# Pool and Vector instructions of the layernorm statistics and of the causal mask, with new constant and cell tiles

A Trainium2 kernel in raw Bass, reviewed for correctness before it was run.

## The reference

~~~python
import numpy as np
import jax
import jax.numpy as jnp
def _softmax(x, axis=-1):
    return jax.nn.softmax(x, axis=axis)
def _gelu(x):
    return jax.nn.gelu(x, approximate=True)
def _silu(x):
    return jax.nn.silu(x)
def _sigmoid(x):
    return jax.nn.sigmoid(x)
def _layernorm(x, axis=-1, eps=1e-05):
    m = jnp.mean(x, axis=axis, keepdims=True)
    v = jnp.var(x, axis=axis, keepdims=True)
    return (x - m) / jnp.sqrt(v + eps)
def _scatter_add(tgt, idx, src, axis=0):
    return tgt.at[idx].add(src)
def _segment_sum(src, seg, n):
    return jax.ops.segment_sum(src, seg, n)
kernel_name = 'mk_xattn_ffn_d2_seqx_r8_54e696'
def setup_inputs(seed: int=0):
    np.random.seed(seed)
    _w = jnp.asarray
    def _rec_inputs():
        import jax
        import jax.numpy as jnp
        _rk = jax.random.key(seed)
        x = -0.0002928 + 1 * jax.random.normal(jax.random.fold_in(_rk, 1), (32, 128, 128), jnp.float32)
        _lenS = 128 - jax.random.randint(jax.random.fold_in(_rk, 7), (32,), 0, max(1, 128 // 4) + 1, jnp.int32)
        _lenS2 = 128 - jax.random.randint(jax.random.fold_in(_rk, 8), (32,), 0, max(1, 128 // 4) + 1, jnp.int32)
        _ctx_1024P = jax.random.normal(jax.random.fold_in(_rk, 11), (32, 16, 128), jnp.float32)
        _ctx_1024c = jax.random.dirichlet(jax.random.fold_in(_rk, 511), 0.3 * jnp.ones((16,), jnp.float32), (32, 128))
        _ctx_1024t = jnp.einsum('bsk,bkd->bsd', _ctx_1024c, _ctx_1024P)
        _ctx_1024t = _ctx_1024t * jax.lax.rsqrt(jnp.mean(jnp.square(_ctx_1024t)) + 1e-12) * 0.953939
        ctx_1024 = -1.39393e-06 + 0.999914 * (_ctx_1024t + 0.3 * jax.random.normal(jax.random.fold_in(_rk, 611), (32, 128, 128), jnp.float32))
        return (x, ctx_1024)
    x, ctx_1024 = _rec_inputs()
    def _L0_xattn_setup():
        import jax, jax.numpy as jnp
        import numpy as np
        D_MODEL = 128
        N_HEAD = 16
        N_D = D_MODEL // N_HEAD
        key = jax.random.key(seed)
        ks = jax.random.split(key, 11)
        B, T, D = (2, 256, D_MODEL)
        s = 1.0 / np.sqrt(D)
        return {'q': jax.random.normal(ks[0], (B, T, D), jnp.float32), 'k': jax.random.normal(ks[1], (B, T, D), jnp.float32), 'v': jax.random.normal(ks[2], (B, T, D), jnp.float32), 'w_q': jax.random.normal(ks[3], (D, D), jnp.float32) * s, 'b_q': jax.random.normal(ks[4], (D,), jnp.float32) * 0.01, 'w_k': jax.random.normal(ks[5], (D, D), jnp.float32) * s, 'b_k': jax.random.normal(ks[6], (D,), jnp.float32) * 0.01, 'w_v': jax.random.normal(ks[7], (D, D), jnp.float32) * s, 'b_v': jax.random.normal(ks[8], (D,), jnp.float32) * 0.01, 'w_o': jax.random.normal(ks[9], (D, D), jnp.float32) * s, 'b_o': jax.random.normal(ks[10], (D,), jnp.float32) * 0.01}
    _L0_xattn_all = _L0_xattn_setup()
    _L0_xattn_in = {k: v for k, v in _L0_xattn_all.items() if k in ('w_q', 'b_q', 'w_k', 'b_k', 'w_v', 'b_v', 'w_o', 'b_o')}
    del _L0_xattn_all
    def _L0_ffn_setup():
        import jax, jax.numpy as jnp
        import numpy as np
        B, S, H, E = (2, 1024, 128, 8)
        SCALE = 0.5
        key = jax.random.key(seed)
        k1, k2 = jax.random.split(key)
        x = jax.random.normal(k1, (B, S, H), dtype=jnp.float32)
        gate_w = jax.random.normal(k2, (E, H), dtype=jnp.float32) * 0.02
        coeff = SCALE * (1.0 + 0.05 * jnp.arange(E, dtype=jnp.float32))
        expert_w = coeff[:, None, None] * jnp.eye(H, dtype=jnp.float32)
        return {'x': x, 'gate_w': gate_w, 'expert_w': expert_w}
    _L0_ffn_all = _L0_ffn_setup()
    _L0_ffn_in = {k: v for k, v in _L0_ffn_all.items() if k in ('gate_w', 'expert_w')}
    del _L0_ffn_all
    def _L1_xattn_setup():
        import jax, jax.numpy as jnp
        import numpy as np
        HIDDEN = 128
        HEADS = 16
        HEAD_DIM = HIDDEN // HEADS
        key = jax.random.key(seed)
        ks = jax.random.split(key, 11)
        B, T, D = (2, 256, HIDDEN)
        s = 1.0 / np.sqrt(D)
        return {'query': jax.random.normal(ks[0], (B, T, D), jnp.float32), 'key': jax.random.normal(ks[1], (B, T, D), jnp.float32), 'value': jax.random.normal(ks[2], (B, T, D), jnp.float32), 'Wq': jax.random.normal(ks[3], (D, D), jnp.float32) * s, 'bq': jnp.zeros((D,), jnp.float32), 'Wk': jax.random.normal(ks[4], (D, D), jnp.float32) * s, 'bk': jnp.zeros((D,), jnp.float32), 'Wv': jax.random.normal(ks[5], (D, D), jnp.float32) * s, 'bv': jnp.zeros((D,), jnp.float32), 'Wo': jax.random.normal(ks[6], (D, D), jnp.float32) * s, 'bo': jnp.zeros((D,), jnp.float32)}
    _L1_xattn_all = _L1_xattn_setup()
    _L1_xattn_in = {k: v for k, v in _L1_xattn_all.items() if k in ('Wq', 'bq', 'Wk', 'bk', 'Wv', 'bv', 'Wo', 'bo')}
    del _L1_xattn_all
    def _L1_ffn_setup():
        import jax, jax.numpy as jnp
        import numpy as np
        NUM_EXPERTS = 8
        TOP_K = 2
        B, T, D, F = (4, 256, 128, 352)
        key = jax.random.key(seed)
        ks = jax.random.split(key, 5)
        return {'x': jax.random.normal(ks[0], (B, T, D), dtype=jnp.float32), 'router_w': jax.random.normal(ks[1], (D, NUM_EXPERTS), dtype=jnp.float32) * 0.02, 'gate_proj': jax.random.normal(ks[2], (NUM_EXPERTS, D, F), dtype=jnp.float32) * 0.02, 'up_proj': jax.random.normal(ks[3], (NUM_EXPERTS, D, F), dtype=jnp.float32) * 0.02, 'down_proj': jax.random.normal(ks[4], (NUM_EXPERTS, F, D), dtype=jnp.float32) * 0.02}
    _L1_ffn_all = _L1_ffn_setup()
    _L1_ffn_in = {k: v for k, v in _L1_ffn_all.items() if k in ('router_w', 'gate_proj', 'up_proj', 'down_proj')}
    del _L1_ffn_all
    return {'x': x, 'ctx_1024': ctx_1024, 'L0_xattn_w_q': _L0_xattn_in['w_q'], 'L0_xattn_b_q': _L0_xattn_in['b_q'], 'L0_xattn_w_k': _L0_xattn_in['w_k'], 'L0_xattn_b_k': _L0_xattn_in['b_k'], 'L0_xattn_w_v': _L0_xattn_in['w_v'], 'L0_xattn_b_v': _L0_xattn_in['b_v'], 'L0_xattn_w_o': _L0_xattn_in['w_o'], 'L0_xattn_b_o': _L0_xattn_in['b_o'], 'L0_ffn_gate_w': _L0_ffn_in['gate_w'], 'L0_ffn_expert_w': _L0_ffn_in['expert_w'], 'L1_xattn_Wq': _L1_xattn_in['Wq'], 'L1_xattn_bq': _L1_xattn_in['bq'], 'L1_xattn_Wk': _L1_xattn_in['Wk'], 'L1_xattn_bk': _L1_xattn_in['bk'], 'L1_xattn_Wv': _L1_xattn_in['Wv'], 'L1_xattn_bv': _L1_xattn_in['bv'], 'L1_xattn_Wo': _L1_xattn_in['Wo'], 'L1_xattn_bo': _L1_xattn_in['bo'], 'L1_ffn_router_w': _L1_ffn_in['router_w'], 'L1_ffn_gate_proj': _L1_ffn_in['gate_proj'], 'L1_ffn_up_proj': _L1_ffn_in['up_proj'], 'L1_ffn_down_proj': _L1_ffn_in['down_proj']}
def reference(x, ctx_1024, L0_xattn_w_q, L0_xattn_b_q, L0_xattn_w_k, L0_xattn_b_k, L0_xattn_w_v, L0_xattn_b_v, L0_xattn_w_o, L0_xattn_b_o, L0_ffn_gate_w, L0_ffn_expert_w, L1_xattn_Wq, L1_xattn_bq, L1_xattn_Wk, L1_xattn_bk, L1_xattn_Wv, L1_xattn_bv, L1_xattn_Wo, L1_xattn_bo, L1_ffn_router_w, L1_ffn_gate_proj, L1_ffn_up_proj, L1_ffn_down_proj):
    import jax
    import jax.numpy as jnp
    def _L0_xattn_ref(q, k, v, w_q, b_q, w_k, b_k, w_v, b_v, w_o, b_o):
        import jax, jax.numpy as jnp
        import numpy as np
        D_MODEL = 128
        N_HEAD = 16
        N_D = D_MODEL // N_HEAD
        B, T, D = q.shape
        H, Dh = (N_HEAD, N_D)
        qp = q @ w_q.T + b_q
        kp = k @ w_k.T + b_k
        vp = v @ w_v.T + b_v
        qh = qp.reshape(B, T, H, Dh).transpose(0, 2, 1, 3)
        kh = kp.reshape(B, T, H, Dh).transpose(0, 2, 1, 3)
        vh = vp.reshape(B, T, H, Dh).transpose(0, 2, 1, 3)
        scale = 1.0 / jnp.sqrt(jnp.asarray(Dh, qh.dtype))
        score = jnp.einsum('bhqd,bhkd->bhqk', qh, kh) * scale
        attn = jax.nn.softmax(score, axis=-1)
        out = jnp.einsum('bhqk,bhkd->bhqd', attn, vh)
        out = out.transpose(0, 2, 1, 3).reshape(B, T, D)
        return out @ w_o.T + b_o
    def _L0_ffn_ref(x, gate_w, expert_w):
        import jax, jax.numpy as jnp
        import numpy as np
        B, S, H, E = (2, 1024, 128, 8)
        SCALE = 0.5
        scores = jnp.einsum('bsh,eh->bse', x, gate_w)
        chosen = jnp.argmax(scores, axis=-1)
        onehot = jax.nn.one_hot(chosen, gate_w.shape[0], dtype=x.dtype)
        expert_out = jnp.einsum('bsh,efh->bsef', x, expert_w)
        return x + jnp.einsum('bsef,bse->bsf', expert_out, onehot)
    def _L1_xattn_ref(query, key, value, Wq, bq, Wk, bk, Wv, bv, Wo, bo):
        import jax, jax.numpy as jnp
        import numpy as np
        HIDDEN = 128
        HEADS = 16
        HEAD_DIM = HIDDEN // HEADS
        B, Tq, D = query.shape
        Tk = key.shape[1]
        H, Hd = (HEADS, HEAD_DIM)
        Q = (query @ Wq + bq).reshape(B, Tq, H, Hd).transpose(0, 2, 1, 3)
        K = (key @ Wk + bk).reshape(B, Tk, H, Hd).transpose(0, 2, 1, 3)
        V = (value @ Wv + bv).reshape(B, Tk, H, Hd).transpose(0, 2, 1, 3)
        scale = jnp.sqrt(jnp.asarray(Hd, Q.dtype))
        scores = jnp.einsum('bhqd,bhkd->bhqk', Q, K) / scale
        causal = jnp.triu(jnp.ones((Tq, Tk), bool), k=1)
        scores = jnp.where(causal[None, None], jnp.asarray(-jnp.inf, scores.dtype), scores)
        attn = jax.nn.softmax(scores, axis=-1)
        out = jnp.einsum('bhqk,bhkd->bhqd', attn, V)
        out = out.transpose(0, 2, 1, 3).reshape(B, Tq, D)
        return out @ Wo + bo
    def _L1_ffn_ref(x, router_w, gate_proj, up_proj, down_proj):
        import jax, jax.numpy as jnp
        import numpy as np
        NUM_EXPERTS = 8
        TOP_K = 2
        B, T, D, F = (4, 256, 128, 352)
        scores = jnp.einsum('btd,de->bte', x, router_w).astype(jnp.float32)
        probs = jax.nn.softmax(scores, axis=-1)
        routing_weights, routing_idx = jax.lax.top_k(probs, TOP_K)
        routing_weights = (routing_weights / jnp.sum(routing_weights, axis=-1, keepdims=True)).astype(x.dtype)
        one_hot = jax.nn.one_hot(routing_idx, NUM_EXPERTS, dtype=x.dtype)
        expert_w = jnp.einsum('btke,btk->bte', one_hot, routing_weights)
        dispatched = jnp.einsum('btd,btke->bted', x, one_hot)
        gate = jnp.einsum('bted,edf->btef', dispatched, gate_proj)
        up = jnp.einsum('bted,edf->btef', dispatched, up_proj)
        acts = jax.nn.silu(gate) * up
        expert_out = jnp.einsum('btef,efd->bted', acts, down_proj)
        return jnp.einsum('bted,bte->btd', expert_out, expert_w)
    x = x + _L0_xattn_ref(_layernorm(x, axis=-1), ctx_1024, ctx_1024, L0_xattn_w_q, L0_xattn_b_q, L0_xattn_w_k, L0_xattn_b_k, L0_xattn_w_v, L0_xattn_b_v, L0_xattn_w_o, L0_xattn_b_o)
    x = x + _L0_ffn_ref(_layernorm(x, axis=-1), L0_ffn_gate_w, L0_ffn_expert_w)
    x = x + _L1_xattn_ref(_layernorm(x, axis=-1), ctx_1024, ctx_1024, L1_xattn_Wq, L1_xattn_bq, L1_xattn_Wk, L1_xattn_bk, L1_xattn_Wv, L1_xattn_bv, L1_xattn_Wo, L1_xattn_bo)
    x = x + _L1_ffn_ref(_layernorm(x, axis=-1), L1_ffn_router_w, L1_ffn_gate_proj, L1_ffn_up_proj, L1_ffn_down_proj)
    return x
_drawn_inputs = setup_inputs
def setup_inputs(seed=0):
    import zlib
    import numpy as np
    out = dict(_drawn_inputs(seed))
    spreads = {'L1_xattn_bq': (0.0, 0.8),
     'L1_xattn_bk': (0.0, 0.8),
     'L1_xattn_bv': (0.0, 0.1),
     'L1_xattn_bo': (0.0, 0.1)}
    factors = {'L0_xattn_b_q': 8.0,
     'L0_xattn_b_k': 8.0,
     'L0_xattn_b_v': 5.698,
     'L0_xattn_b_o': 5.574,
     'L0_ffn_gate_w': 2.702,
     'L1_ffn_router_w': 8.0,
     'L1_ffn_gate_proj': 8.0,
     'L1_ffn_up_proj': 8.0,
     'L1_ffn_down_proj': 8.0}
    for name, (base, spread) in spreads.items():
        noise = np.random.default_rng([zlib.crc32(name.encode()), seed]).standard_normal(out[name].shape)
        drawn = base * np.exp(spread * noise) if base else spread * noise
        out[name] = jnp.asarray(drawn.astype(out[name].dtype))
    for name, factor in factors.items():
        out[name] = (out[name] * factor).astype(out[name].dtype)
    return out
~~~

## The kernel before

This version passed the check below.

Parts that the change does not touch are left out, as marked.

~~~python
from contextlib import ExitStack
import concourse.bass as bass
from concourse import mybir
ALU = mybir.AluOpType
ACT = mybir.ActivationFunctionType
AX_X = mybir.AxisListType.X
F32 = mybir.dt.float32
BF16 = mybir.dt.bfloat16
B = 32
T = 128
D = 128
H = 16
DH = D // H
G = 4
NG = B // G
GT = G * T
VW = DH + 1
Q_PARTS = (0, 0, 0, 1, 1, 2)
K_PARTS = (0, 1, 2, 0, 1, 0)
PROD = DH * len(Q_PARTS)
ROWS = PROD + 2
C4 = 4
NC = H // C4
E = 8
F = 352
FCH = ((0, 128), (128, 128), (256, 96))
NEG = -1e30
EPS = 1e-5
# ... lines 29 to 48 left out
    body(Group(0, 0))
    body(Group(0, 1))
    with eng.Fori(1, NG // 2) as i:
        body(Group(i, 0))
        body(Group(i, 1))
def middle_groups(eng, body):
    with eng.Fori(0, NG // 2 - 1) as i:
        body(Group(i, 1))
        body(Group(i + 1, 0))
FIRST, LAST = Group(0, 0), Group(NG // 2 - 1, 1)
def build(nc, a, out):
    ctx = ExitStack()
    in_use = []
    def sem(name):
        in_use.append(nc.alloc_semaphore(name=name))
        return in_use[-1]
    def clear_semaphores():
        nc.clear_and_free_semaphores(in_use)
        nc.all_engine_barrier()
        in_use.clear()
    def scratch(name, shape, dt):
        return nc.dram_tensor(name, shape, dt, kind="Internal").ap()
    with ctx:
        def sb(name, shape, dt=F32, to=ctx):
            return to.enter_context(nc.sbuf_tensor(name, shape, dt))
        bank = [ctx.enter_context(nc.psum_tensor(f"bank{i}", [128, 512], F32)) for i in range(8)]
        q_parts = scratch("q_parts", (3, D, B * T), BF16)
        k_parts = scratch("k_parts", (2, 3, D, B * T), BF16)
        v_ones = scratch("v_ones", (2, B, T, H * VW), F32)
        x_attn0 = scratch("x_attn0", (B, T, D), F32)
        x_ffn0 = scratch("x_ffn0", (B, T, D), F32)
        x_attn1 = scratch("x_attn1", (B, T, D), F32)
        ident = sb("ident", [128, 128])
        ident4 = sb("ident4", [128, 4, 128], BF16)
        future = sb("future", [128, 128], BF16)
        wq = [sb(f"wq{l}", [128, D]) for l in range(2)]
        wk = [sb(f"wk{l}", [128, D]) for l in range(2)]
        wv = [sb(f"wv{l}", [128, D]) for l in range(2)]
        wo = [sb(f"wo{l}", [128, D]) for l in range(2)]
        bq = [sb(f"bq{l}", [128, 1]) for l in range(2)]
        bk = [sb(f"bk{l}", [128, 1]) for l in range(2)]
        bv = [sb(f"bv{l}", [128, D]) for l in range(2)]
        bo = [sb(f"bo{l}", [128, D]) for l in range(2)]
        expert0_w = sb("expert0_w", [128, E, D])
        gate0_w = sb("gate0_w", [128, E])
        minus_half = sb("minus_half", [128, G])
        rank = sb("expert_rank", [128, G, E])
        rank = sb("rank", [128, G, E])
        def prepare():
            loaded, zeroed, ones_set = sem("p_loaded"), sem("p_zeroed"), sem("p_ones")
            turned, kept, made = sem("p_turned"), sem("p_kept"), sem("p_made")
            with ExitStack() as own, nc.Block() as block:
                w_raw = [sb(f"w_raw{i}", [128, D], to=own) for i in range(4)]
                e_raw = sb("e_raw", [128, E, D], to=own)
                g_raw = sb("g_raw", [E, D], to=own)
                loads = [(w_raw[i][:], a[n]) for i, n in enumerate(
                    ("L0_xattn_w_q", "L0_xattn_w_k", "L0_xattn_w_v", "L0_xattn_w_o"))]
                loads += [(g_raw[:], a["L0_ffn_gate_w"]),
                          (e_raw[:], a["L0_ffn_expert_w"].rearrange("e f h -> f e h")),
                          (wq[1][:], a["L1_xattn_Wq"]), (wk[1][:], a["L1_xattn_Wk"]),
                          (wv[1][:], a["L1_xattn_Wv"]), (wo[1][:], a["L1_xattn_Wo"])]
                for l, pre in enumerate(("L0_xattn_b_", "L1_xattn_b")):
                    loads += [(bq[l][:], a[pre + "q"].unsqueeze(1)), (bk[l][:], a[pre + "k"].unsqueeze(1)),
                              (bv[l][:], a[pre + "v"].partition_broadcast(128)),
                              (bo[l][:], a[pre + "o"].partition_broadcast(128))]
                @block.sync
                def _(sp):
                    for to, src in loads:
                        sp.dma_start(to, src).then_inc(loaded, 16)
                    sp.wait_ge(loaded, 16 * len(loads))
                @block.gpsimd
                def _(pool):
                    pool.memset(ident[:], 0.0).then_inc(zeroed, 1)
                    pool.memset(ident4[:], 0.0).then_inc(zeroed, 1)
                    pool.memset(future[:], 0.0).then_inc(zeroed, 1)
                    pool.memset(minus_half[:], -0.5).then_inc(made, 1)
                    for e in range(E):
                        pool.memset(rank[:, :, e], float(E - e))
                    pool.wait_ge(zeroed, 3)
                    pool.affine_select(out=ident[:], in_=ident[:], compare_op=ALU.not_equal, fill=1.0, base=0,
                                       pattern=[[-1, 128]], channel_multiplier=1).then_inc(made, 1)
                    pool.affine_select(out=ident4[:], in_=ident4[:], compare_op=ALU.not_equal, fill=1.0, base=0,
                                       pattern=[[0, 4], [-1, 128]], channel_multiplier=1).then_inc(made, 1)
                    pool.affine_select(out=future[:], in_=future[:], compare_op=ALU.is_ge, fill=NEG, base=0,
                                       pattern=[[1, 128]], channel_multiplier=-1).then_inc(made, 1)
                @block.tensor
                def _(pe):
                    pe.wait_ge(loaded, 16 * len(loads))
                    pe.wait_ge(made, 4)
                    for i in range(4):
                        pe.transpose(bank[0][:, i * D:(i + 1) * D], w_raw[i][:], ident[:])
                    for e in range(E):
                        pe.transpose(bank[1 + e // 4][:, e % 4 * D:(e % 4 + 1) * D], e_raw[:, e, :], ident[:])
                    pe.transpose(bank[3][:, 0:E], g_raw[:], ident[0:E, 0:E]).then_inc(turned, 1)
                @block.vector
                def _(dve):
                    dve.wait_ge(turned, 1)
                    for i, w in enumerate((wq, wk, wv, wo)):
                        dve.tensor_copy(w[0][:], bank[0][:, i * D:(i + 1) * D])
                    for c in range(2):
                        dve.tensor_copy(expert0_w[:, 4 * c:4 * c + 4, :], bank[1 + c][:].rearrange("p (e d) -> p e d", e=4))
                    dve.tensor_copy(gate0_w[:], bank[3][:, 0:E]).then_inc(kept, 1)
        def layernorm_dve(dve, src, stats, mv, xn, rstd, s_in, n_in, s_stats, s_mv, s_rstd, s_xn, n):
            wait(dve, s_in, n_in)
            for t in range(G):
                last = dve.bn_stats(stats[:, t, :], src[:, t, :])
            last.then_inc(s_stats, 1)
            wait(dve, s_stats, n + 1)
            for t in range(G):
                last = dve.bn_aggr(mv[:, t, :], stats[:, t, :])
            last.then_inc(s_mv, 1)
            wait(dve, s_rstd, n + 1)
            for t in range(G):
                last = dve.tensor_scalar(xn[:, t, :], src[:, t, :], mv[:, t, 0:1], rstd[:, t:t + 1],
                                         ALU.subtract, ALU.mult)
            last.then_inc(s_xn, 1)
        def rstd_pool(pool, mv, veps, rstd, s_mv, s_veps, s_rstd, n):
            wait(pool, s_mv, n + 1)
            pool.tensor_scalar(veps[:], mv[:, :, 1], EPS, None, ALU.add).then_inc(s_veps, 1)
            wait(pool, s_veps, n + 1)
            pool.tensor_tensor(rstd[:], veps[:], minus_half[:], ALU.pow).then_inc(s_rstd, 1)
        def project_keys_values():
            ctx_in, turned, kept = [sem(f"kv_ctx{p}") for p in range(2)], sem("kv_turned"), sem("kv_kept")
            k_ps, v_ps = sem("kv_k_ps"), sem("kv_v_ps")
            part0, rest0, part1, part2 = sem("kv_part0"), sem("kv_rest0"), sem("kv_part1"), sem("kv_part2")
            v_done, ones = sem("kv_v_done"), sem("kv_ones")
            k_out, v_out = ([[sem(f"kv_{k}{p}{l}") for l in range(2)] for p in range(2)] for k in ("k_out", "v_out"))
            with ExitStack() as own, nc.Block() as block:
                c_in = [sb(f"c_in{p}", [128, G, D], to=own) for p in range(2)]
                c_t = [sb(f"c_t{p}", [128, GT], to=own) for p in range(2)]
                parts = [[sb(f"kparts{p}{l}", [128, 3, GT], BF16, own) for l in range(2)] for p in range(2)]
                rest = [sb(f"krest{l}", [128, GT], to=own) for l in range(2)]
                vals = [[sb(f"vals{p}{l}", [128, G * H, VW], to=own) for l in range(2)] for p in range(2)]
                t_bank, k_bank, v_bank = bank[0:2], bank[2:4], bank[4:6]
                @block.sync
                def _(sp):
                    def load(g):
                        n, p = g.n, g.p
                        wait(sp, turned, n - 1)
                        sp.dma_start(c_in[p][:], a["ctx_1024"][bass.ds(n * G, G)].rearrange("b t d -> t b d")
                                     ).then_inc(ctx_in[p], 16)
                    all_groups(sp, load)
                @block.tensor
                def _(pe):
                    def body(g):
                        n, p = g.n, g.p
                        wait(pe, ctx_in[p], g.turn * 16 + 16)
                        wait(pe, kept, n - 1)
                        for t in range(G):
                            mm = pe.transpose(t_bank[p][:, t * T:(t + 1) * T], c_in[p][:, t, :], ident[:])
                        mm.then_inc(turned, 1)
                        wait(pe, kept, n + 1)
                        for l in range(2):
                            wait(pe, rest0, n * 2 + l - 1)
                            pe.matmul(k_bank[l][:], wk[l][:], c_t[p][:], start=True, stop=True).then_inc(k_ps, 1)
                            wait(pe, v_done, n * 2 + l - 1)
                            for t in range(G):
                                mm = pe.matmul(v_bank[l][:, t * D:(t + 1) * D], c_t[p][:, t * T:(t + 1) * T],
                                               wv[l][:], start=True, stop=True)
                            mm.then_inc(v_ps, 1)
                    all_groups(pe, body)
                @block.scalar
                def _(act):
                    def body(g):
# ... lines 213 to 231 left out
                def _(dve):
# ... lines 233 to 236 left out
                    def body(g):
                        n, p = g.n, g.p
                        for l in range(2):
                            wait(dve, part0, n * 2 + l + 1)
                            wait(dve, part2, n * 2 + l - 1)
                            dve.scalar_tensor_tensor(out=rest[l][:], in0=k_bank[l][:], scalar=bk[l][:],
                                                     in1=parts[p][l][:, 0, :], op0=ALU.add,
                                                     op1=ALU.subtract).then_inc(rest0, 1)
                            wait(dve, v_ps, n * 2 + l + 1)
                            wait(dve, v_out[p][l], g.turn * 16)
                            dve.tensor_tensor(
                                vals[p][l][:, :, 0:DH], v_bank[l][:].rearrange("t (h d) -> t h d", d=DH),
                                bv[l][:].unsqueeze(1).broadcast_to([128, G, D]).rearrange("t b (h d) -> t b h d", d=DH),
                                ALU.add).then_inc(v_done, 1)
                    all_groups(dve, body)
                @block.gpsimd
# ... lines 253 to 268 left out
        def project_queries(l, x_src):
            s = lambda name: sem(f"q{l}_{name}")
            x_in, stats_s, mv_s, veps_s, rstd_s, xn_s = [s("x0"), s("x1")], s("stats"), s("mv"), s("veps"), s("rstd"), s("xn")
            turned, kept, q_ps = s("turned"), s("kept"), s("q_ps")
            part0, rest0, part1, part2, q_out = s("part0"), s("rest0"), s("part1"), s("part2"), [s("out0"), s("out1")]
            with ExitStack() as own, nc.Block() as block:
# ... lines 275 to 277 left out
                stats = [sb(f"qst{l}{p}", [128, G, 6], to=own) for p in range(2)]
                mv = [sb(f"qmv{l}{p}", [128, G, 2], to=own) for p in range(2)]
                veps = [sb(f"qve{l}{p}", [128, G], to=own) for p in range(2)]
                rstd = [sb(f"qrs{l}{p}", [128, G], to=own) for p in range(2)]
                parts = [sb(f"qparts{l}{p}", [128, 3, GT], BF16, own) for p in range(2)]
# ... lines 283 to 293 left out
                def _(pool):
                    def body(g):
                        n, p = g.n, g.p
                        rstd_pool(pool, mv[p], veps[p], rstd[p], mv_s, veps_s, rstd_s, n)
                        wait(pool, part1, n + 1)
                        pool.tensor_tensor(parts[p][:, 2, :], rest[p][:], parts[p][:, 1, :], ALU.subtract
# ... lines 300 to 302 left out
                def _(dve):
                    def body(g):
                        n, p = g.n, g.p
                        wait(dve, turned, n - 1)
                        layernorm_dve(dve, x_g[p], stats[p], mv[p], xn[p], rstd[p], x_in[p], g.turn * 16 + 16,
                                      stats_s, mv_s, rstd_s, xn_s, n)
                        wait(dve, part0, n + 1)
                        dve.scalar_tensor_tensor(out=rest[p][:], in0=q_bank[p][:], scalar=bq[l][:],
                                                 in1=parts[p][:, 0, :], op0=ALU.add, op1=ALU.subtract
                                                 ).then_inc(rest0, 1)
                    all_groups(dve, body)
# ... lines 314 to 344 left out
        def attention(l, x_src, x_dst):
# ... lines 346 to 355 left out
            QK_IN, VX_IN = 16 * 2 * len(Q_PARTS), 16 * 2
            with ExitStack() as own, nc.Block() as block:
# ... lines 358 to 363 left out
                max_t = [sb(f"mt{l}{p}", [2 * H, T], BF16, own) for p in range(2)]
                probs = [sb(f"pr{l}{c}", [128, C4 * T], to=own) for c in range(NC)]
                o_t = [sb(f"ot{l}{p}", [128, C4 * T], to=own) for p in range(2)]
                rec = [sb(f"rc{l}{p}", [128, H], to=own) for p in range(2)]
# ... lines 368 to 372 left out
                def _(sp):
                    def load_qk(g):
                        wait(sp, st_ps, (g.n - 1) * G * NC)
                        for side, src, which in ((qq, q_parts, Q_PARTS), (kk, k_parts[l], K_PARTS)):
                            for r, part in enumerate(which):
# ... lines 378 to 380 left out
                    def load_vx(g):
                        wait(sp, pv_s, (g.n - 1) * G * NC)
                        sp.dma_start(vv[g.p][:], v_ones[l][bass.ds(g.n * G, G)].rearrange("b t c -> t b c")
                                     ).then_inc(vx_in[g.p], 16)
# ... lines 385 to 417 left out
                def _(pe):
                    def scores(q, c):
                        if c == 0 and q.b == 0:
                            wait(pe, qk_in[q.g.p], (q.g.turn + 1) * QK_IN)
                        wait(pe, max_s, q.m * NC + c - 1)
                        to, t = s_bank[c % 2], slice(q.b * T, (q.b + 1) * T)
                        if causal:
# ... lines 425 to 435 left out
                    def scores_t(q, c):
                        if c == 0:
                            wait(pe, mt_in[q.p], (q.turn + 1) * 16)
                        wait(pe, exp_s, q.m * NC + c - 1)
                        t = slice(q.b * T, (q.b + 1) * T)
                        for j in range(C4):
# ... lines 442 to 444 left out
                    def mix(q, c):
                        if c == 0 and q.b == 0:
                            wait(pe, vx_in[q.g.p], (q.g.turn + 1) * VX_IN)
                        if c == 0:
                            wait(pe, ot_s, q.m - 1)
                        wait(pe, probs_s, q.m * NC + c + 1)
                        for j in range(C4):
                            h = c * C4 + j
# ... lines 453 to 456 left out
                    def turn_output(q):
                        wait(pe, ot_s, q.m + 1)
                        wait(pe, norm_s, q.m)
                        for c in range(NC):
                            mm = pe.transpose(oq_bank[:, c * T:(c + 1) * T], o_t[q.p][:, c * T:(c + 1) * T], ident[:])
                        mm.then_inc(oq_ps, 1)
# ... lines 463 to 469 left out
                    def body(g, first=False, last=False):
                        for b in range(G):
                            q = Seq(g, b)
                            past = None if first and b == 0 else q.ahead(-1)
                            to_come = None if last and b + 2 >= G else q.ahead(2)
                            for c in range(NC):
                                scores_t(q, c)
                                if to_come:
# ... lines 478 to 480 left out
                                elif past:
                                    mix(past, NC - 1)
                                if c == 1 and past:
                                    turn_output(past)
# ... lines 485 to 493 left out
                    for b in range(2):
                        for c in range(NC):
                            scores(Seq(FIRST, b), c)
                        turn_maxima(Seq(FIRST, b))
# ... lines 498 to 500 left out
                    end = Seq(LAST, G - 1)
                    mix(end, NC - 1)
                    turn_output(end)
                    turn_normalised(end)
                    project(end)
                @block.scalar
                def _(act):
                    def exponential(q, c):
                        wait(act, st_ps, q.m * NC + c + 1)
                        wait(act, pv_s, (q.m - 1) * NC + c + 1)
                        act.activation(probs[c][:], st_bank[c % 2][:], ACT.Exp, scale=scale).then_inc(exp_s, 1)
                    def keep_output(q):
                        wait(act, pv_s, (q.m + 1) * NC)
                        wait(act, oq_ps, q.m - 1)
                        act.copy(o_t[q.p][:], o_bank[q.p][:]).then_inc(ot_s, 1)
# ... lines 516 to 523 left out
                    def body(g, first=False, last=False):
                        for b in range(G):
                            q = Seq(g, b)
                            past = None if first and b == 0 else q.ahead(-1)
                            exponential(q, 0)
                            if past:
# ... lines 530 to 545 left out
                def _(dve):
                    def reduce_chunk(q, c):
                        wait(dve, s_ps, q.m * NC + c + 1)
                        if c == 0:
                            wait(dve, split_s, q.m - 1)
# ... lines 551 to 553 left out
                    def cut_maxima(q):
                        wait(dve, max_s, (q.m + 1) * NC)
                        wait(dve, mt_ps, q.m - 1)
                        dve.tensor_copy(max_parts[q.p][:, 0:H], neg_max[q.p][:]).then_inc(hi_s, 1)
# ... lines 558 to 560 left out
                    def normalise(q):
# ... lines 562 to 565 left out
                        wait(dve, on_ps, q.m - 1)
                        dve.tensor_tensor(o_n[q.p][:].rearrange("q (h d) -> q h d", d=DH), view[:, :, 0:DH],
                                          rec[q.p][:].unsqueeze(2).broadcast_to([128, H, DH]), ALU.mult
                                          ).then_inc(norm_s, 1)
                    def add(q):
                        wait(dve, y_ps, q.m + 1)
                        wait(dve, biased_s, q.g.n + 1)
                        rows = xx[q.g.p][:, q.b, :]
                        dve.tensor_tensor(rows, m_bank[:, 0:D], rows, ALU.add).then_inc(y_s, 1)
                    def body(g, first=False, last=False):
                        for b in range(G):
                            q = Seq(g, b)
                            past = None if first and b == 0 else q.ahead(-1)
                            to_come = None if last and b + 2 >= G else q.ahead(2)
                            if to_come:
                                reduce_chunk(to_come, 0)
                                reduce_chunk(to_come, 1)
                            if past:
                                normalise(past)
                            if to_come:
                                reduce_chunk(to_come, 2)
                                reduce_chunk(to_come, 3)
                                cut_maxima(to_come)
                            if past:
                                add(past)
                    for p in range(2):
                        dve.memset(kk[p][32:ROWS, :, :], 1.0).then_inc(ones_s, 1)
                    dve.memset(probs[0][:], 0.0).then_inc(zero_s, 1)
                    for b in range(2):
                        for c in range(NC):
                            reduce_chunk(Seq(FIRST, b), c)
                        cut_maxima(Seq(FIRST, b))
                    body(FIRST, first=True)
                    middle_groups(dve, body)
                    body(LAST, last=True)
                    normalise(Seq(LAST, G - 1))
                    add(Seq(LAST, G - 1))
                @block.gpsimd
                def _(pool):
                    def bias(g):
                        wait(pool, vx_in[g.p], (g.turn + 1) * VX_IN)
                        pool.tensor_tensor(xx[g.p][:], xx[g.p][:], bo[l][:].unsqueeze(1).broadcast_to([128, G, D]),
                                           ALU.add).then_inc(biased_s, 1)
                    def mask(q, c):
                        wait(pool, exp_s, q.m * NC + c + 1)
                        pool.affine_select(out=probs[c][:], in_=probs[c][:], compare_op=ALU.is_ge, fill=0.0, base=0,
                                           pattern=[[0, C4], [1, T]], channel_multiplier=-1).then_inc(masked_s, 1)
                    def body(g):
                        bias(g)
                        if causal:
                            for b in range(G):
                                for c in range(NC):
                                    mask(Seq(g, b), c)
                    all_groups(pool, body)
        def experts0(x_src, x_dst):
            s = lambda name: sem(f"e0_{name}")
            x_in, x_out = ([s(f"{k}{p}") for p in range(2)] for k in ("x_in", "x_out"))
            stats_s, mv_s, veps_s, rstd_s, xn_s, sum_s = s("stats"), s("mv"), s("veps"), s("rstd"), s("xn"), s("sum")
            turned, kept, sc_ps = s("turned"), s("kept"), s("sc_ps")
            top_s, tie_s, rank_s, best_s, hot_s = s("top"), s("tie"), s("rank"), s("best"), s("hot")
            hot_ps, chosen_s, y_ps, y_s, z_ps, z_s = s("hot_ps"), s("chosen"), s("y_ps"), s("y"), s("z_ps"), s("z")
            with ExitStack() as own, nc.Block() as block:
                two = lambda name, shape, dt=F32: [sb(f"e0{name}{p}", shape, dt, own) for p in range(2)]
                x_g, xn, xn_t = two("x", [128, G, D]), two("xn", [128, G, D]), two("xt", [128, GT])
                stats, mv, veps, rstd = two("st", [128, G, 6]), two("mv", [128, G, 2]), two("ve", [128, G]), two("rs", [128, G])
                top, best = two("top", [128, G]), two("best", [128, G])
                tie, ranked = two("tie", [128, G, E]), two("rk", [128, G, E])
                hot = two("hot", [128, G, E], BF16)
                chosen, y_t = two("ch", [128, GT]), two("y", [128, GT])
                t_bank, sc_bank, hot_bank, y_bank, z_bank = bank[0], bank[1], bank[2:4], bank[4:6], bank[6]
                @block.sync
                def _(sp):
                    def load(g):
                        wait(sp, x_out[g.p], g.turn * 16)
                        sp.dma_start(x_g[g.p][:], x_src[bass.ds(g.n * G, G)].rearrange("b t d -> t b d")
                                     ).then_inc(x_in[g.p], 16)
                    def store(g):
                        wait(sp, z_s, g.n + 1)
                        sp.dma_start(x_dst[bass.ds(g.n * G, G)].rearrange("b t d -> t b d"), x_g[g.p][:]
                                     ).then_inc(x_out[g.p], 16)
                    def body(g):
                        store(g.before())
                        load(g.after())
                    load(FIRST)
                    load(FIRST.after())
                    middle_groups(sp, body)
                    store(LAST.before())
                    store(LAST)
                    for p in range(2):
                        sp.wait_ge(x_out[p], 16 * (NG // 2))
                @block.gpsimd
                def _(pool):
                    def body(g):
                        rstd_pool(pool, mv[g.p], veps[g.p], rstd[g.p], mv_s, veps_s, rstd_s, g.n)
                        wait(pool, xn_s, g.n + 1)
                        pool.tensor_tensor(x_g[g.p][:], x_g[g.p][:], xn[g.p][:], ALU.add).then_inc(sum_s, 1)
                    all_groups(pool, body)
                @block.vector
                def _(dve):
                    def normalise(g):
                        wait(dve, turned, g.n - 1)
                        wait(dve, sum_s, g.n - 1)
                        layernorm_dve(dve, x_g[g.p], stats[g.p], mv[g.p], xn[g.p], rstd[g.p], x_in[g.p],
                                      g.turn * 16 + 16, stats_s, mv_s, rstd_s, xn_s, g.n)
                    def route(g):
# ... lines 671 to 676 left out
                        wait(dve, tie_s, g.n + 1)
                        dve.tensor_tensor(ranked[p][:], tie[p][:], rank[:], ALU.mult).then_inc(rank_s, 1)
                        wait(dve, rank_s, g.n + 1)
                        dve.tensor_reduce(best[p][:], ranked[p][:], AX_X, ALU.max).then_inc(best_s, 1)
# ... lines 681 to 684 left out
                    def choose(g, e):
                        k = g.n * E + e
                        wait(dve, hot_ps, k + 1)
                        wait(dve, y_ps, k - 1)
                        dve.tensor_tensor(chosen[e % 2][:], hot_bank[e % 2][:], xn_t[g.p][:], ALU.mult).then_inc(chosen_s, 1)
                    def add(g):
                        wait(dve, z_ps, g.n + 1)
                        wait(dve, sum_s, g.n + 1)
                        dve.tensor_tensor(x_g[g.p][:], z_bank[:].rearrange("t (g d) -> t g d", g=G), x_g[g.p][:], ALU.add
                                          ).then_inc(z_s, 1)
                    def back(g, ahead):
                        for e in range(E):
# ... lines 697 to 699 left out
                            if e == 5 and ahead:
                                route(ahead)
                        add(g)
                    normalise(FIRST)
                    route(FIRST)
                    back(FIRST, FIRST.after())
                    middle_groups(dve, lambda g: back(g, g.after()))
                    back(LAST, None)
                @block.tensor
                def _(pe):
# ... lines 710 to 759 left out
                    middle_groups(pe, lambda g: back(g, g.after()))
                    back(LAST, None)
                @block.scalar
                def _(act):
# ... lines 764 to 779 left out
        def experts1(x_src, x_dst):
            s = lambda name: sem(f"e1_{name}")
            x_in, x_out = ([s(f"{k}{p}") for p in range(2)] for k in ("x_in", "x_out"))
            w_in = s("w_in")
            stats_s, mv_s, veps_s, rstd_s, xn_s = s("stats"), s("mv"), s("veps"), s("rstd"), s("xn")
            turned, kept, sc_ps, small, exp_s = s("turned"), s("kept"), s("sc_ps"), s("small"), s("exp")
            weights_s, gate_ps, up_ps, silu_s, act_s, down_ps, sum_s = (
                s(k) for k in ("weights", "gate_ps", "up_ps", "silu", "act", "down_ps", "sum"))
            NF = len(FCH)
            STEPS = 19
            with ExitStack() as own, nc.Block() as block:
# ... lines 791 to 794 left out
                x_g, xn, xn_t = two("x", [128, G, D]), two("xn", [128, G, D]), two("xt", [128, GT])
                stats, mv, veps, rstd = two("st", [128, G, 6]), two("mv", [128, G, 2]), two("ve", [128, G]), two("rs", [128, G])
                shifted, probs = two("sh", [128, G, E]), two("pr", [128, G, E])
                work = sb("e1work", [128, 6, G, E], to=own)
# ... lines 799 to 830 left out
                def _(pool):
                    all_groups(pool, lambda g: rstd_pool(pool, mv[g.p], veps[g.p], rstd[g.p], mv_s, veps_s, rstd_s, g.n))
                @block.vector
                def _(dve):
                    def normalise(g):
                        wait(dve, turned, g.n - 1)
                        layernorm_dve(dve, x_g[g.p], stats[g.p], mv[g.p], xn[g.p], rstd[g.p], x_in[g.p],
                                      g.turn * 16 + 16, stats_s, mv_s, rstd_s, xn_s, g.n)
                    def wide(column):
                        return col[:, column, :].unsqueeze(2).broadcast_to([128, G, E])
                    def route(g):
# ... lines 842 to 850 left out
                        wait(dve, exp_s, g.n + 1)
                        step(dve.tensor_reduce(col[:, 1, :], probs[p][:], AX_X, ALU.add))
                        step(dve.reciprocal(col[:, 2, :], col[:, 1, :]))
                        step(dve.tensor_tensor(work[:, 0], probs[p][:], wide(2), ALU.mult))
                        for k in range(2):
                            left = work[:, 0] if k == 0 else work[:, 4]
                            step(dve.tensor_reduce(col[:, 3 + k, :], left, AX_X, ALU.max))
                            step(dve.tensor_tensor(work[:, 1], left, wide(3 + k), ALU.is_ge))
                            step(dve.tensor_tensor(work[:, 1], work[:, 1], rank[:], ALU.mult))
                            step(dve.tensor_reduce(col[:, 5, :], work[:, 1], AX_X, ALU.max))
                            dve.tensor_tensor(work[:, 2 + k], work[:, 1], wide(5), ALU.is_equal)
                            if k == 0:
                                step(dve.tensor_tensor(work[:, 5], work[:, 1], wide(5), ALU.is_equal))
                                step(dve.scalar_tensor_tensor(out=work[:, 4], in0=work[:, 5], scalar=-2.0, in1=work[:, 0],
                                                              op0=ALU.mult, op1=ALU.add))
                        step(dve.tensor_tensor(col[:, 6, :], col[:, 3, :], col[:, 4, :], ALU.add))
                        step(dve.reciprocal(col[:, 7, :], col[:, 6, :]))
                        step(dve.tensor_tensor(work[:, 5], work[:, 2], work[:, 3], ALU.add))
                        step(dve.tensor_tensor(work[:, 1], work[:, 5], work[:, 0], ALU.mult))
                        wait(dve, sum_s, (g.n - 1) * E * G)
                        dve.tensor_tensor(weights[p][:], work[:, 1], wide(7), ALU.mult).then_inc(weights_s, 1)
                    def activate(g, e, f):
                        k = (g.n * E + e) * NF + f
# ... lines 874 to 877 left out
                        dve.tensor_tensor(acts[e % 2][f][0:fn, :], up_bank[k_parity(e, f)][0:fn, :], silu[k_parity(e, f)][0:fn, :],
                                          ALU.mult).then_inc(act_s, 1)
                    def add(g, e):
                        if e == 0:
                            wait(dve, weights_s, g.n + 1)
                        wait(dve, down_ps, g.n * E + e + 1)
                        for t in range(G):
                            if e:
                                wait(dve, sum_s, (g.n * E + e - 1) * G + t + 1)
                            dve.scalar_tensor_tensor(out=x_g[g.p][:, t, :], in0=down_bank[e % 2][:, t * D:(t + 1) * D],
                                                     scalar=weights[g.p][:, t, e:e + 1], in1=x_g[g.p][:, t, :],
                                                     op0=ALU.mult, op1=ALU.add).then_inc(sum_s, 1)
                    def back(g, ahead):
                        for e in range(E):
                            for f in range(NF):
                                activate(g, e, f)
                            if e:
                                add(g, e - 1)
                            if e == 1 and ahead:
                                normalise(ahead)
                            if e == 4 and ahead:
                                route(ahead)
                        add(g, E - 1)
                    normalise(FIRST)
                    route(FIRST)
# ... lines 903 to 993 left out
INS = ["x", "ctx_1024",
# ... lines 995 to 998 left out
def kernel(**inputs):
# ... lines 1000 to 1004 left out
    for name in INS:
        arrays[name] = np.ascontiguousarray(inputs[name])
        aps[name] = nc.dram_tensor(name, arrays[name].shape, mybir.dt.from_np(arrays[name].dtype), kind="ExternalInput").ap()
    out = nc.dram_tensor("out", (B, T, D), F32, kind="ExternalOutput").ap()
# ... lines 1009 to 1012 left out
~~~

## The change

The change makes a plain elementwise instruction or a memset the first instruction after certain counted waits. In the layernorm, the Pool's epsilon addition becomes a `tensor_tensor` against a constant tile, and a one-column memset precedes `bn_aggr` on the Vector engine. In the causal mask, a one-column multiply precedes `affine_select` on Pool. The cells are written and never used as data, so the results should stay the same.

~~~diff
--- before.py
+++ after.py
@@ -90,9 +90,10 @@
         bv = [sb(f"bv{l}", [128, D]) for l in range(2)]
         bo = [sb(f"bo{l}", [128, D]) for l in range(2)]
         expert0_w = sb("expert0_w", [128, E, D])
         gate0_w = sb("gate0_w", [128, E])
-        minus_half = sb("minus_half", [128, G])
+        minus_half, epsilon = sb("minus_half", [128, G]), sb("epsilon", [128, G])
+        pool_cell, dve_cell = sb("pool_cell", [128, NC]), sb("dve_cell", [128, 1])
         rank = sb("expert_rank", [128, G, E])
         rank = sb("rank", [128, G, E])
         def prepare():
             loaded, zeroed, ones_set = sem("p_loaded"), sem("p_zeroed"), sem("p_ones")
@@ -121,8 +122,10 @@
                     pool.memset(ident[:], 0.0).then_inc(zeroed, 1)
                     pool.memset(ident4[:], 0.0).then_inc(zeroed, 1)
                     pool.memset(future[:], 0.0).then_inc(zeroed, 1)
                     pool.memset(minus_half[:], -0.5).then_inc(made, 1)
+                    pool.memset(epsilon[:], EPS)
+                    pool.memset(pool_cell[:], 0.0)
                     for e in range(E):
                         pool.memset(rank[:, :, e], float(E - e))
                     pool.wait_ge(zeroed, 3)
                     pool.affine_select(out=ident[:], in_=ident[:], compare_op=ALU.not_equal, fill=1.0, base=0,
@@ -153,8 +156,9 @@
             for t in range(G):
                 last = dve.bn_stats(stats[:, t, :], src[:, t, :])
             last.then_inc(s_stats, 1)
             wait(dve, s_stats, n + 1)
+            dve.memset(dve_cell[:], 0.0)
             for t in range(G):
                 last = dve.bn_aggr(mv[:, t, :], stats[:, t, :])
             last.then_inc(s_mv, 1)
             wait(dve, s_rstd, n + 1)
@@ -163,9 +167,9 @@
                                          ALU.subtract, ALU.mult)
             last.then_inc(s_xn, 1)
         def rstd_pool(pool, mv, veps, rstd, s_mv, s_veps, s_rstd, n):
             wait(pool, s_mv, n + 1)
-            pool.tensor_scalar(veps[:], mv[:, :, 1], EPS, None, ALU.add).then_inc(s_veps, 1)
+            pool.tensor_tensor(veps[:], mv[:, :, 1], epsilon[:], ALU.add).then_inc(s_veps, 1)
             wait(pool, s_veps, n + 1)
             pool.tensor_tensor(rstd[:], veps[:], minus_half[:], ALU.pow).then_inc(s_rstd, 1)
         def project_keys_values():
             ctx_in, turned, kept = [sem(f"kv_ctx{p}") for p in range(2)], sem("kv_turned"), sem("kv_kept")
@@ -607,8 +611,9 @@
                         pool.tensor_tensor(xx[g.p][:], xx[g.p][:], bo[l][:].unsqueeze(1).broadcast_to([128, G, D]),
                                            ALU.add).then_inc(biased_s, 1)
                     def mask(q, c):
                         wait(pool, exp_s, q.m * NC + c + 1)
+                        pool.tensor_tensor(pool_cell[:, c:c + 1], epsilon[:, 0:1], epsilon[:, 0:1], ALU.mult)
                         pool.affine_select(out=probs[c][:], in_=probs[c][:], compare_op=ALU.is_ge, fill=0.0, base=0,
                                            pattern=[[0, C4], [1, T]], channel_multiplier=-1).then_inc(masked_s, 1)
                     def body(g):
                         bias(g)
~~~

## The check

The check is the build for the chip, then a run in the instruction-level simulator with its race detector on. The run must end, and the outputs must be finite and agree with the reference within bounds. The ways it can end:

A. it passes
B. a data race: two accesses to the same memory (SBUF, PSUM or DRAM) that nothing orders, a PSUM bank conflict among them
C. a semaphore race: a wait that different increments can meet, or an increment or clear that is not ordered with a wait and can change what the wait sees
D. deadlock or hang: instructions wait on each other for ever, whether the build finds the cycle, the simulator stops, or the run times out
E. NaN or inf turns up in an output or on the way
F. wrong values: finite, but they differ from the reference by more than the check allows
G. a read of memory that was never written or still holds another tile's data, or an access out of bounds
H. the build refuses the kernel: no space, an operand or instruction that the hardware rules do not allow, or a check of the builder such as low-precision accumulation
I. the chip stops the program with an error

## The review, before the run

**`epsilon`.** It is written once in `prepare` by `pool.memset(epsilon[:], EPS)`, which has no increment of its own. It is read on Pool by `rstd_pool` and `mask`, both in later blocks.
- The memset sits before the `rank` memsets, which also carry no increment and whose tile the Vector engine reads in `experts0` and `experts1`. That arrangement passed before.
- The three `affine_select(...).then_inc(made, 1)` follow it on Pool. `pe.wait_ge(made, 4)` needs all four increments: one from `minus_half` and three from the selects.
- The new memsets add nothing to `made` or `zeroed`, so the counts of 4 and 3 still mean the same events.
- All 4 columns are written, so nothing unwritten is read.

**`veps`.** `pool.tensor_tensor(veps[:], mv[:, :, 1], epsilon[:], ALU.add)` takes three [128, 4] operands. The `mv` view has step 2, as before.
- All operands are fp32 in SBUF and start at partition 0.
- The add is the same fp32 `var + 1e-5`.
- It keeps `.then_inc(s_veps, 1)`, and `wait(pool, s_veps, n + 1)` still guards the `pow`.

**`dve_cell`.** Only `dve.memset(dve_cell[:], 0.0)` writes it, and nothing reads it. The question is write after write between calls of `layernorm_dve`.
- The memset of group n comes before the `bn_aggr` that carries `last.then_inc(s_mv, 1)`.
- Pool waits `s_mv` for n + 1 and then raises `s_rstd`. The Vector engine waits `s_rstd` for n + 1 before it leaves the function.
- So the memset of group n + 1 follows that of group n through a semaphore chain. The chain needs only in-order completion on the Vector engine.
- The `bn_stats` loop already depends on that, since one increment covers four instructions.
- The memset does not come between a write and its guard: `wait(dve, s_stats, n + 1)` precedes both it and `bn_aggr`.

**`pool_cell`.** This deserves the least trust. `mask(q, c)` writes column c with no increment, and the next write of that column is `mask` for the following sequence, four masks later.
- The `affine_select` right after it raises `masked_s`, to q.m·4 + c + 1.
- In the causal layer `mix(q, c)` waits `probs_s` for q.m·4 + c + 1. `probs_s` must be `masked_s` there; its definition is not shown, but `probs` itself needs the same order.
- `exponential` of the next sequence waits `pv_s` for q.m·4 + c + 1, and the next `mask` waits the `exp_s` that it raises.
- For q.m = 5, c = 2: the select brings `masked_s` to 23, `mix` waits 23, and the exponential of sequence 6 waits `pv_s` ≥ 23. It then raises `exp_s` to 27, which is what `mask(6, 2)` waits for.
- Neighbouring masks write different columns, so they cannot overlap.
- What remains open is whether the detector lets the select's increment cover the multiply before it on Pool. The Trainium skill's GPSIMD Engine Reference warns about Pool instructions that read partitions another core wrote. Here each core rewrites only its own partitions, and nothing reads the cell.
- The memset of `pool_cell` in `prepare` is several blocks earlier.

**Deadlock and semaphore races.** No wait or increment is added, removed or moved. Every new unsignalled instruction is followed in its block by a signalled one on the same engine.

**Loops.** The new operands have static addresses, the same in every turn of `Fori`.

**Space and rules.** The tiles add 36 bytes of data per partition, plus any padding. The visible buffers leave wide room: `expert0_w` takes 4 KiB and the four `probs` tiles 8 KiB. Neither new Pool operation touches PSUM. `tensor_tensor` on Pool with `pow` and `ADD` was already in use, and so was `dve.memset`. Tile names do not collide in the visible code, and `NC` is 4 at the allocation.

**Numerics.** `eps * eps` is 1e-10, finite and discarded. The mask still applies to `probs[c]` after `wait(pool, exp_s, ...)`.

A 93%, B 3%, C 0.5%, D 0.5%, E 0.5%, F 0.5%, G 0.5%, H 1%, I 0.5%
Forecast: A

## The result

The version passed the check.

## An earlier try

An earlier version of this change failed with a data race:

~~~text
RaceCondition: Single-core race (core 0)
READ(pool_cell) without proper synchronization with prior op WRITE(pool_cell) which is Pool instruction #137, but this READ is only synchronized with Pool instructions through #135.
Prior Instruction I-7438 :  PL TensorTensor wait:S[a1_exp]>=1 out=[dt.float32@pool_cell_set:[[1, 128], [1, 1]]] in=[dt.float32@pool_cell_set:[[1, 128], [1, 1]], dt.float32@pool_cell_set:[[1, 128], [1, 1]]] op=AluOpType.mult 
Current Instruction I-7441 :  PL TensorTensor wait:S[a1_exp]>=2 out=[dt.float32@pool_cell_set:[[1, 128], [1, 1]]] in=[dt.float32@pool_cell_set:[[1, 128], [1, 1]], dt.float32@pool_cell_set:[[1, 128], [1, 1]]] op=AluOpType.mult 
~~~

From that version to this one:

~~~diff
--- before.py
+++ after.py
@@ -86,19 +86,19 @@
         wv = [sb(f"wv{l}", [128, D]) for l in range(2)]
         wo = [sb(f"wo{l}", [128, D]) for l in range(2)]
         bq = [sb(f"bq{l}", [128, 1]) for l in range(2)]
         bk = [sb(f"bk{l}", [128, 1]) for l in range(2)]
         bv = [sb(f"bv{l}", [128, D]) for l in range(2)]
         bo = [sb(f"bo{l}", [128, D]) for l in range(2)]
         expert0_w = sb("expert0_w", [128, E, D])
         gate0_w = sb("gate0_w", [128, E])
         minus_half, epsilon = sb("minus_half", [128, G]), sb("epsilon", [128, G])
-        pool_cell, dve_cell = sb("pool_cell", [128, 1]), sb("dve_cell", [128, 1])
+        pool_cell, dve_cell = sb("pool_cell", [128, NC]), sb("dve_cell", [128, 1])
         rank = sb("expert_rank", [128, G, E])
         rank = sb("rank", [128, G, E])
         def prepare():
             loaded, zeroed, ones_set = sem("p_loaded"), sem("p_zeroed"), sem("p_ones")
             turned, kept, made = sem("p_turned"), sem("p_kept"), sem("p_made")
             with ExitStack() as own, nc.Block() as block:
                 w_raw = [sb(f"w_raw{i}", [128, D], to=own) for i in range(4)]
                 e_raw = sb("e_raw", [128, E, D], to=own)
                 g_raw = sb("g_raw", [E, D], to=own)
@@ -606,19 +606,19 @@
                     add(Seq(LAST, G - 1))
                 @block.gpsimd
                 def _(pool):
                     def bias(g):
                         wait(pool, vx_in[g.p], (g.turn + 1) * VX_IN)
                         pool.tensor_tensor(xx[g.p][:], xx[g.p][:], bo[l][:].unsqueeze(1).broadcast_to([128, G, D]),
                                            ALU.add).then_inc(biased_s, 1)
                     def mask(q, c):
                         wait(pool, exp_s, q.m * NC + c + 1)
-                        pool.tensor_tensor(pool_cell[:], pool_cell[:], pool_cell[:], ALU.mult)
+                        pool.tensor_tensor(pool_cell[:, c:c + 1], epsilon[:, 0:1], epsilon[:, 0:1], ALU.mult)
                         pool.affine_select(out=probs[c][:], in_=probs[c][:], compare_op=ALU.is_ge, fill=0.0, base=0,
                                            pattern=[[0, C4], [1, T]], channel_multiplier=-1).then_inc(masked_s, 1)
                     def body(g):
                         bias(g)
                         if causal:
                             for b in range(G):
                                 for c in range(NC):
                                     mask(Seq(g, b), c)
                     all_groups(pool, body)
~~~

## Which parts matter

Each of these was run through the same check:

- the change without its part at lines 125 to 125 (from `for e in range(E):`) of the kernel before: read memory that it had not written, or went out of bounds ("RuntimeError: Attempt to read data for sbuf tensor epsilon (id: 28) accessed memory that's uninitialized")
- the change without its part at lines 157 to 157 (from `for t in range(G):`) of the kernel before: passed the check
- the change without its part at lines 167 to 167 (from `pool.tensor_scalar(veps[:], mv[:, :, 1], EPS, None, ALU.add).then_inc(`) of the kernel before: passed the check

## Why

The riskiest place is `pool_cell`, and the earlier try shows why. There the cell was one column wide, and each mask ran `pool.tensor_tensor(pool_cell[:], pool_cell[:], pool_cell[:], ALU.mult)`, which reads what the previous mask wrote. The detector reported the read in the instruction waiting `S[a1_exp]>=2` against the write in the one waiting `S[a1_exp]>=1`. By `q.m * NC + c + 1` these are chunks 1 and 0 of sequence 0.

No semaphore orders those two. `exponential(q, 1)` at q.m = 0 waits `pv_s` for (0 − 1)·4 + 2 = −2, which asks nothing of Pool. The Scalar engine can therefore raise `exp_s` to 2 without hearing that the first mask finished. Program order on Pool did not count: the read was "only synchronized with Pool instructions through #135" and the write was #137.

The present line is `pool.tensor_tensor(pool_cell[:, c:c + 1], epsilon[:, 0:1], epsilon[:, 0:1], ALU.mult)`. Two things changed:
- The inputs are `epsilon`, which nothing writes after `prepare`, so no mask reads a cell.
- Chunk c writes only column c, so masks of different chunks share no bytes of the cell.

A column is written again four masks later, and there a chain exists. For column 0:
- The select of sequence 0 raises `masked_s` to 1.
- `mix(0, 0)` waits `probs_s` for 1.
- `exponential(1, 0)` waits `pv_s` for 1 and raises `exp_s` to 5.
- `mask(1, 0)` waits for 5.

Two links, `probs_s` being `masked_s` in the causal layer and `mix` raising `pv_s` once per chunk, are on lines left out. The waits on them use matching counts, and the reuse of `probs[c]` needs the same chain.

The multiply has no increment; the select behind it carries one. The report states coverage as "through" an instruction number, which fits an increment that also covers earlier instructions of the same engine. The pass agrees with this.

Keeping one column while reading `epsilon` would leave neighbouring masks writing the same bytes with no semaphore order between them. Keeping four columns with the old self-read would order each read through the four-mask chain. Neither was run, so the evidence does not separate the two halves of the repair.

`epsilon` itself depends on `pool.memset(epsilon[:], EPS)`. Without the part holding the two memsets, the check stopped at an uninitialized read of `epsilon`. That run does not show whether the `pool_cell` memset is needed. This version never reads the cell, so by the code it is not (not run).

`dve_cell` is rewritten once per group. The memset precedes the `bn_aggr` that raises `s_mv`. Pool waits `s_mv` for n + 1 and leads to `s_rstd`, for which the Vector engine waits before leaving the function. Without this part the check also passed, so for the check the memset is harmless but not required.

`pool.tensor_tensor(veps[:], mv[:, :, 1], epsilon[:], ALU.add)` adds the same fp32 constant in all four columns and keeps its increment. With the original `tensor_scalar` in its place the check passed too.

No run shown leaves out the multiply in `mask` alone, and none says what any part gains in time.

## On a chip

The pass does not show how the chip's eight Pool cores overlap the multiply and the select. The Trainium skill's GPSIMD Engine Reference says that consecutive Pool instructions are no barrier between cores, and that an instruction completes when all eight are done; each core rewrites its own partitions here, so the select's completion should cover the multiply, but that is inferred and no chip run is shown.

## The review in hindsight

The forecast of a pass was right. The steps that decided it were "nothing reads the cell" and "Neighbouring masks write different columns, so they cannot overlap", together with the traced chain for the second write of a column (`masked_s` 23, `pv_s` 23, `exp_s` 27). The earlier try failed in exactly this tile, so naming `pool_cell` as the place of least trust was also right.

The review left open whether the select's increment covers the unsignalled multiply before it on Pool. The pass, and the wording "through #135" in the earlier report, point to yes.

One thin spot: for `epsilon` the review mostly leaned on the likeness to the `rank` memsets and did not quote what orders the blocks. The conclusion held.

## What to carry to other kernels

When a small dummy or scratch cell is added to a repeated instruction, treat it as a real buffer: the detector flagged a Pool read of a cell written by an earlier Pool instruction, although both sat in program order on one engine. Give neighbouring trips disjoint columns, feed them from a constant, and trace with numbers the semaphore chain that reaches the next write of the same column. Check also that every new constant tile is filled before its first reader; leaving that fill out ended in an uninitialized read.
